# A change to a kernel

A Trainium2 kernel in raw Bass. Each change is traced through the code before it is run; then its result is given, and at the end why.

## The inputs

The reference program's inputs, by name, type and shape:

~~~text
L0_attn_X: float32 [2, 4096, 256]
L0_attn_W_in: float32 [1288, 256]
L0_attn_conv_w: float32 [768, 4]
L0_attn_conv_b: float32 [768]
L0_attn_dt_bias: float32 [8]
L0_attn_A_log: float32 [8]
L0_attn_D: float32 [8]
L0_attn_norm_w: float32 [512]
L0_attn_W_out: float32 [256, 512]
L0_ffn_gate_w: float32 [256, 64]
L0_ffn_shared_gate_w: float32 [256, 1]
L0_ffn_shared_gate_up_w: float32 [256, 1024]
L0_ffn_shared_down_w: float32 [512, 256]
L0_ffn_expert_gate_up_w: float32 [64, 256, 256]
L0_ffn_expert_down_w: float32 [64, 128, 256]
~~~

## The kernel

This version passes the check below. Parts that the changes do not touch are left out, as marked.

~~~python
import numpy as np
import concourse.bass as bass
from concourse import mybir
from concourse.alu_op_type import AluOpType as ALU
from contextlib import ExitStack
F32 = mybir.dt.float32
F32R = mybir.dt.float32r
BF16 = mybir.dt.bfloat16
U32 = mybir.dt.uint32
ACT = mybir.ActivationFunctionType
AX = mybir.AxisListType
P = 128
NB, LEN, DM = 2, 4096, 256
STEPS = LEN // P
TILES = NB * STEPS
TOK = NB * LEN
KD = DM // P
DI, NH, HD, NS = 512, 8, 64, 128
CONV = DI + 2 * NS
CT = CONV // P
TAPS = 4
HALO = TAPS - 1
KI = DI // P
ZA = DI // 2 - NH
EPS = 1e-5
NE, TOPK, CAP = 64, 8, 128
FI, FS = 128, 512
ROW = DM + NE
NEVER = -3.0e38
HALF = P // 2
BOUND, GRID, BURIED = 128.0, 12288.0, 32768.0
def is_number(j):
    return isinstance(j, int)
def plain(v):
    return v.bitcast(F32)
def follows(step):
    return not is_number(step) or step > 0
def build(nc, x_d, w_in_d, conv_w_d, conv_b_d, dt_bias_d, a_log_d, d_d, norm_w_d, w_out_d,
          gate_d, sgate_d, sgu_d, sdown_d, egu_d, edown_d, out_d):
    tokens_d = nc.dram_tensor("token_table", (TOK + CAP, ROW), F32, kind="Internal").ap()
    routed_d = nc.dram_tensor("routed_sum", (TOK + CAP, DM), F32, kind="Internal").ap()
    counts_d = nc.dram_tensor("count_table", ((TILES + 1) * NE, P), F32, kind="Internal").ap()
    shared_d = nc.dram_tensor("shared_rows", (STEPS // 4, P, NB * DM), F32, kind="Internal").ap()
    xnt_d = nc.dram_tensor("normed_transposed", (STEPS, P, KD * NB * P), F32, kind="Internal").ap()
    ctx = ExitStack()
    with ctx:
        def sb(name, shape, dt=F32):
            return ctx.enter_context(nc.sbuf_tensor(name, shape, dt))
        phase = []
        def sem(name):
            if not phase:
                phase.append(ExitStack())
            phase.append(phase[0].enter_context(nc.semaphore(name)))
            return phase[-1]
# ... lines 55 to 59 left out
                def _(eng):
                    for n in starts:
                        end = n
                        while end in numbers:
                            end += 1
                        eng.sem_clear(range(n, end))
            phase.pop(0).close()
            phase.clear()
        def sems(name, n=2):
            return [sem(f"{name}{k}") for k in range(n)]
# ... lines 70 to 84 left out
        bank = [ctx.enter_context(nc.psum_tensor(f"bank{k}", [P, 512], F32)) for k in range(6)]
        bank_s = ctx.enter_context(nc.psum_tensor("bank_s", [P, 2, 512], F32))
        bank += [bank_s[:, k, :] for k in range(2)]
        memory = ExitStack()
        arena = [memory.enter_context(nc.sbuf_tensor("mamba_arena", [P, 21250], F32)), 0]
        def view(*shape):
            n = int(np.prod(shape))
            v = arena[0][:, arena[1]:arena[1] + n]
            arena[1] += n
            assert arena[1] <= arena[0].shape[1], arena[1]
            names = "abcd"[:len(shape)]
            if len(shape) > 1:
                v = v.rearrange(f"p ({' '.join(names)}) -> p {' '.join(names)}",
                                **{k: s for k, s in zip(names[1:], shape[1:])})
            return v
# ... lines 100 to 102 left out
        conv_w = view(CT, TAPS)
        conv_b = view(CT, 1)
        norm_w = view(KI, 1)
        dt_bias = view(NB, NH)
        a_neg = view(NB, NH)
        d_skip = view(NH)
        half = view(CT, NB, P)
# ... lines 110 to 112 left out
        gate_z = view(NB, DI)
# ... lines 114 to 116 left out
        x_tok = view(NB, NH, HD)
        xdt = view(NB, NH, HD)
# ... lines 119 to 129 left out
        mv_x, mv_o, mv_2 = view(NB, 2), view(NB, 2), view(NB, 2)
        ve_x, ve_o, ve_2 = view(NB), view(NB), view(NB)
        rs_x, rs_o, rs_2 = view(NB), view(NB), view(NB)
        shift_o, square_sum, eps_o = view(NB), view(NB), view(NB)
        shift_x, shift_2 = view(NB), view(NB)
        sp = {k: view(NB, NH) for k in ("x", "nabs", "u", "w", "d", "ln", "num", "den", "q", "inv", "sp", "dt", "a", "a_grid")}
        logit = view(NB, NE + 1)
        top8 = view(NB, TOPK)
        neg_max = view(NB)
        expd = view(NB, NE)
        rest = view(NB, NE)
        picked = view(NB, NE)
        top_sum = view(NB)
        top_inv = view(NB)
        chosen = memory.enter_context(nc.sbuf_tensor("chosen", [P, NB, NE], BF16))
        def part(name, *shape):
            return memory.enter_context(nc.sbuf_tensor(name, [P, *shape], F32R))
        E_IN = 2 * DI + 2 * NS + NH
# ... lines 148 to 151 left out
        head_of = memory.enter_context(nc.sbuf_tensor("head_of", [P, NH], F32))
        run_t = memory.enter_context(nc.sbuf_tensor("run_t", [P, P], F32))
        run_parts = memory.enter_context(nc.sbuf_tensor("run_parts", [P, 2, NB, 2, 2 * NH], F32))
        a_all = memory.enter_context(nc.sbuf_tensor("a_all", [P, 6 * NH], F32))
        steps_a = a_all[:, 0:4 * NH].rearrange("p (b k h) -> p b k h", b=NB, k=2)
# ... lines 157 to 160 left out
        zeros = memory.enter_context(nc.sbuf_tensor("zeros", [P, ROW], F32))
# ... lines 162 to 171 left out
            def _(pool):
                for m, v in ((identity, 0.0), (upto, 1.0), (beyond, 1.0), (ones, 1.0), (minus_half, -0.5)):
                    nc.gpsimd.memset(m[:, :], v).then_inc(s_mem, 1)
                pool.wait_ge(s_mem, 5)
                nc.gpsimd.affine_select(out=identity[:, :], in_=identity[:, :], compare_op=ALU.not_equal,
                                        fill=1.0, base=0, pattern=[[-1, P]], channel_multiplier=1).then_inc(s_sel, 1)
                nc.gpsimd.affine_select(out=upto[:, :], in_=upto[:, :], compare_op=ALU.is_ge,
                                        fill=0.0, base=0, pattern=[[1, P]], channel_multiplier=-1).then_inc(s_sel, 1)
                nc.gpsimd.affine_select(out=beyond[:, :], in_=beyond[:, :], compare_op=ALU.is_gt,
                                        fill=0.0, base=0, pattern=[[-1, P]], channel_multiplier=1).then_inc(s_sel, 1)
# ... lines 182 to 209 left out
            def _(act):
                act.wait_ge(s_wraw, 16 * 8)
                nc.scalar.activation(a_neg, a_neg, ACT.Exp).then_inc(s_alog, 1)
                act.wait_ge(s_wload, 16 * 4)
                nc.scalar.activation(w_in_hi[:, :, :], w_in_raw, ACT.Copy).then_inc(s_high, 1)
            @block.sync
            def _(sp_):
                sp_.dma_start(w_out, w_out_d.rearrange("(k p) m -> p k m", p=P)).then_inc(s_wraw, 16)
                sp_.dma_start(norm_w, norm_w_d.rearrange("p (k one) -> p k one", one=1)).then_inc(s_wraw, 16)
                sp_.dma_start(conv_w, conv_w_d).then_inc(s_wraw, 16)
                sp_.dma_start(conv_b, conv_b_d.rearrange("p (c one) -> p c one", one=1)).then_inc(s_wraw, 16)
                for b in range(NB):
                    sp_.dma_start(a_neg[:, b, :], a_log_d.partition_broadcast(P)).then_inc(s_wraw, 16)
                    sp_.dma_start(dt_bias[:, b, :], dt_bias_d.partition_broadcast(P)).then_inc(s_wload, 16)
                sp_.dma_start(d_skip, d_d.partition_broadcast(P)).then_inc(s_wraw, 16)
                sp_.dma_start(w_in_raw, w_in_d.rearrange("(k p) e -> p k e", p=P)).then_inc(s_wload, 16)
                sp_.dma_start(w_gate[:, :, 0:NE], gate_d.rearrange("(k p) e -> p k e", p=P)).then_inc(s_wload, 16)
                sp_.dma_start(w_sgate, sgate_d).then_inc(s_wraw, 16)
        def of_step(t, j):
            if is_number(j):
                return t[:, :, j]
            if len(t.shape) == 3:
                return t[:, :, bass.ds(j, 1)].rearrange("p b o -> p (b o)")
            return t[:, :, bass.ds(j, 1), :].rearrange("p b o d -> p b (o d)")
# ... lines 234 to 236 left out
        x_mean = sem("x_mean")
        x_var = sem("x_var")
        x_scale = sem("x_scale")
        x_shift = sem("x_shift")
        x_normed = sem("x_normed")
        xn_turned = sem("xn_turned")
        xnt_high_ready = sem("xnt_high_ready")
        xnt_ready = sem("xnt_ready")
        z_projected0, z_projected1, z_projected2 = sem("z_projected0"), sem("z_projected1"), sem("z_projected2")
        dt_raw = sem("dt_raw")
        dt_nabs = sem("dt_nabs")
        dt_exp = sem("dt_exp")
        dt_more = sem("dt_more")
        dt_ln = sem("dt_ln")
        dt_grown = sem("dt_grown")
        dt_ratio = sem("dt_ratio")
        dt_inverse = sem("dt_inverse")
        dt_soft = sem("dt_soft")
        dt_ready = sem("dt_ready")
        a_ready = sem("a_ready")
        a_grid = sem("a_grid")
        a_high = sem("a_high")
        a_split = sem("a_split")
# ... lines 260 to 264 left out
        run_kept, run_spread = sem("run_kept"), sem("run_spread")
        projected0, projected1, projected2, projected3, projected4, projected5 = sem("projected0"), sem("projected1"), sem("projected2"), sem("projected3"), sem("projected4"), sem("projected5")
        newest0, newest2 = sem("newest0"), sem("newest2")
        tap1_0, tap1_1, tap0_2, tap1_2 = sem("tap1_0"), sem("tap1_1"), sem("tap0_2"), sem("tap1_2")
        conv_ready0, conv_ready1, conv_ready2 = sem("conv_ready0"), sem("conv_ready1"), sem("conv_ready2")
        xc_ready = sem("xc_ready")
        bc_ready = sem("bc_ready")
        gate_ready1, gate_ready0 = sem("gate_ready1"), sem("gate_ready0")
        cb_done = sem("cb_done")
        cb_ready = sem("cb_ready")
        x_turned0, x_turned1 = sem("x_turned0"), sem("x_turned1")
        x_tok_ready0, x_tok_ready1 = sem("x_tok_ready0"), sem("x_tok_ready1")
        xdt_ready0 = sem("xdt_ready0")
        xw_ready0, xw_ready1 = sem("xw_ready0"), sem("xw_ready1")
        skip_ready0, skip_ready1 = sem("skip_ready0"), sem("skip_ready1")
        seg_done0, seg_done1 = sem("seg_done0"), sem("seg_done1")
# ... lines 281 to 297 left out
        o_mean = sem("o_mean")
        o_var = sem("o_var")
        o_scale = sem("o_scale")
        o_shift = sem("o_shift")
# ... lines 302 to 304 left out
        x2_mean = sem("x2_mean")
        x2_var = sem("x2_var")
        x2_scale = sem("x2_scale")
        x2_shift = sem("x2_shift")
# ... lines 309 to 315 left out
        top_found = sem("top_found")
        max_ready = sem("max_ready")
        rest_ready = sem("rest_ready")
        chosen_ready = sem("chosen_ready")
# ... lines 320 to 328 left out
        counts_stored, end_kept = sem("counts_stored"), sem("end_kept")
        wsgu_loaded, wsdown_loaded = sem("wsgu_loaded"), sem("wsdown_loaded")
        shared_high = sem("shared_high")
        DEPTH_1, AHEAD = 5, 3
        def real(j):
            return not is_number(j) or 0 <= j < STEPS
        def shared_piece(gate_up, down, c):
            return gate_up[:, c // 2, (c % 2) * FS:(c % 2 + 1) * FS] if c < 4 else down[:, 2 * (c - 4):2 * (c - 4) + 2, :].rearrange("p k d -> p (k d)")
        def draining(i):
            return is_number(i) and i >= STEPS
        def flat(v):
            return v.rearrange("p h d -> p (h d)")
        def per_head(v):
            return v.unsqueeze(2).broadcast_to([P, NH, HD])
        def pipeline(eng, iteration):
            for i in range(DEPTH_1 + 2):
                iteration(i)
            with eng.Fori(DEPTH_1 + 2, STEPS - AHEAD) as i:
                iteration(i)
            for i in range(STEPS - AHEAD, STEPS + DEPTH_1):
                iteration(i)
        with nc.Block() as block:
            @block.sync
            def _(eng):
                def load(j):
                    eng.dma_start(of_step(x_all, j),
                                  x_d[:, bass.ds(j * P, P), :].rearrange("b p d -> p b d")).then_inc(x_loaded, 16)
# ... lines 356 to 396 left out
            def _(eng):
                def transpose(out, in_):
                    return nc.tensor.transpose(out, in_, identity[:, :])
                def terms(x, w):
                    return [(n, k, x[i], w[j]) for n, (k, i, j) in
                            enumerate((k, i, j) for k in range(KD) for i, j in ((0, 0), (0, 1), (1, 0)))]
                xnt, w_in, LAST = (xnt_hi, xnt_lo), (w_in_hi, w_in_lo), 3 * KD - 1
                def iteration(i):
# ... lines 405 to 499 left out
                    if real(j1):
                        if is_number(j1) and real(j1):
                            eng.wait_ge(mix_ready1, j1 + 1)
                        for h in range(NH):
                            last = nc.tensor.matmul(bank[2][:, h * HD:(h + 1) * HD], decay[:, 1, h, :], xdt[:, 1, h, :], start=True, stop=True)
                        last.then_inc(intra_done1, 1)
                    if real(j0):
                        if real(j0 - 1):
                            eng.wait_ge(yt_ready0, j0)
                        eng.wait_ge(a_split, j0 + 1)
                        nc.tensor.matmul(bank[4][:, 0:6 * NH], upto[:, :], a_all[:, :], start=True, stop=True)
                        for q, mask in enumerate((beyond, ones)):
# ... lines 512 to 600 left out
            def _(eng):
                def copy(out, in_):
                    return nc.scalar.activation(out, in_, ACT.Copy)
                def normalise(out, x, shift, scale):
                    for b in range(NB):
                        last = nc.scalar.activation(out[:, b, :], x[b], ACT.Identity, bias=shift[:, b:b + 1], scale=scale[:, b:b + 1])
                    return last
                def iteration(i):
# ... lines 609 to 656 left out
                            eng.wait_ge(wsdown_loaded, 16)
                        copy(shared_piece(wsgu_hi, wsdown_hi, i), shared_piece(wsgu_raw, wsdown_raw, i)).then_inc(shared_high, 1)
                    if real(j0):
                        eng.wait_ge(dt_nabs, j0 + 1)
                        nc.scalar.activation(sp["u"], sp["nabs"], ACT.Exp).then_inc(dt_exp, 1)
                    if real(j0):
                        eng.wait_ge(projected3, j0 + 1)
                        nc.scalar.activation(half[:, 3], bank[5][:, 0:NB * (HALO + P)].rearrange("p (b t) -> p b t", b=NB)[:, :, HALO:], ACT.Identity, bias=conv_b[:, 3, :], scale=conv_w[:, 3, TAPS - 1:TAPS])
                    if real(j0):
                        eng.wait_ge(dt_more, j0 + 1)
                        nc.scalar.activation(sp["ln"], sp["w"], ACT.Ln).then_inc(dt_ln, 1)
                    if real(j0):
                        eng.wait_ge(projected2, j0 + 1)
                        nc.scalar.activation(half[:, 2], bank[6][:, 0:NB * (HALO + P)].rearrange("p (b t) -> p b t", b=NB)[:, :, HALO:], ACT.Identity, bias=conv_b[:, 2, :], scale=conv_w[:, 2, TAPS - 1:TAPS]).then_inc(newest2, 1)
                    if real(j0):
                        eng.wait_ge(projected4, j0 + 1)
                        nc.scalar.activation(half[:, 4], bank[3][:, 0:NB * (HALO + P)].rearrange("p (b t) -> p b t", b=NB)[:, :, HALO:], ACT.Identity, bias=conv_b[:, 4, :], scale=conv_w[:, 4, TAPS - 1:TAPS])
                    if real(j0):
                        eng.wait_ge(projected5, j0 + 1)
                        nc.scalar.activation(half[:, 5], bank[7][:, 0:NB * (HALO + P)].rearrange("p (b t) -> p b t", b=NB)[:, :, HALO:], ACT.Identity, bias=conv_b[:, 5, :], scale=conv_w[:, 5, TAPS - 1:TAPS])
                    if real(j1):
                        eng.wait_ge(y_turned0, j1 + 1)
                        copy(yt[:, 0].rearrange("p c t -> p (c t)"), bank[4][:, :]).then_inc(yt_ready0, 1)
                    if real(j2):
                        if is_number(j2) and real(j2):
                            eng.wait_ge(o_shift, j2 + 1)
                        normalise(o_norm, [bank[0][:, b * DM:(b + 1) * DM] for b in range(NB)], shift_o, rs_o).then_inc(o_applied, 1)
                    if real(j4):
# ... lines 685 to 706 left out
                    if real(j0):
                        if real(j0 - 1):
                            eng.wait_ge(y_ready1, j0)
                        nc.scalar.activation(gate_z[:, :, 0:ZA], bank[1][:, :].rearrange("p (b f) -> p b f", b=NB)[:, :, 0:ZA], ACT.Silu).then_inc(gate_ready0, 1)
                    if real(j0):
                        eng.wait_ge(conv_ready1, j0 + 1)
                        nc.scalar.activation(xbc[:, 0:KI], half[:, 0:KI], ACT.Silu).then_inc(xc_ready, 1)
                    if real(j0):
                        eng.wait_ge(conv_ready2, j0 + 1)
                        nc.scalar.activation(xbc[:, KI:CT], half[:, KI:CT], ACT.Silu).then_inc(bc_ready, 1)
                    if real(j0):
                        eng.wait_ge(z_projected2, j0 + 1)
# ... lines 719 to 744 left out
            def _(eng):
                def tt(out, a, b, op):
                    return nc.vector.tensor_tensor(out, a, b, op)
                def iteration(i):
# ... lines 749 to 755 left out
                    if real(j0):
                        eng.wait_ge(x_stats, j0 + 1)
                        eng.nop(nofuse=True)
                        for b in range(NB):
                            last = nc.vector.bn_aggr(mv_x[:, b, :], st_x[:, b, :])
                        last.then_inc(x_mean, 1)
                    if real(j1):
                        eng.wait_ge(x_tok_ready1, j1 + 1)
                        tt(xdt[:, 1], x_tok[:, 1], per_head(sp["dt"][:, 1, :]), ALU.mult)
                    if real(j5):
                        if is_number(j5) and real(j5):
                            eng.wait_ge(counts_ready, j5 + 1)
                        eng.nop(nofuse=True)
                        nc.vector.tensor_copy(count_now[:, :], counts[:, P - 1:P])
                    if real(j1):
                        eng.wait_ge(read_done0, j1 + 1)
                        tt(y[:, 0], bank[4][:, :].rearrange("p (h d) -> p h d", h=NH), per_head(decays[:, 0, 0, :]), ALU.mult).then_inc(inter_ready0, 1)
                    if real(j0):
                        eng.wait_ge(x_scale, j0 + 1)
                        nc.vector.scalar_tensor_tensor(shift_x, mv_x[:, :, 0], -1.0, rs_x, ALU.mult, ALU.mult).then_inc(x_shift, 1)
                    if real(j1):
                        if real(j1 - 1):
                            eng.wait_ge(squares_ready1, j1)
# ... lines 779 to 788 left out
                        last.then_inc(o_stats, 1)
                    if real(j3):
                        eng.wait_ge(x2_scale, j3 + 1)
                        nc.vector.scalar_tensor_tensor(shift_2, mv_2[:, :, 0], -1.0, rs_2, ALU.mult, ALU.mult).then_inc(x2_shift, 1)
                    if real(j0):
                        eng.wait_ge(xnt_high_ready, j0 + 1)
                        tt(xnt_lo[:, :, :, HALO:], bank[3][:, :].rearrange("p (k b t) -> p k b t", k=KD, b=NB), plain(xnt_hi[:, :, :, HALO:]), ALU.subtract).then_inc(xnt_ready, 1)
                    if real(j2):
                        eng.wait_ge(o_stats, j2 + 1)
# ... lines 798 to 805 left out
                    if real(j4):
                        eng.wait_ge(logit_ready, j4 + 1)
                        eng.nop(nofuse=True)
                        for b in range(NB):
                            last = nc.vector.max(top8[:, b, :], logit[:, b, 0:NE])
                        last.then_inc(top_found, 1)
                    if real(j4):
                        eng.wait_ge(top_found, j4 + 1)
                        eng.nop(nofuse=True)
                        for b in range(NB):
                            last = nc.vector.match_replace(rest[:, b, :], top8[:, b, :], logit[:, b, 0:NE], NEVER)
                        last.then_inc(rest_ready, 1)
                    if real(j1):
                        eng.wait_ge(state_decayed0, j1 + 1)
                        tt(state[:, 0], bank[1][:, :].rearrange("p (h d) -> p h d", h=NH), state[:, 0], ALU.add).then_inc(state_ready0, 1)
# ... lines 821 to 824 left out
                    if real(j0):
                        eng.wait_ge(newest0, j0 + 1)
                        nc.vector.scalar_tensor_tensor(half[:, 0], bank[4][:, 0:NB * (HALO + P)].rearrange("p (b t) -> p b t", b=NB)[:, :, 0:0 + P], conv_w[:, 0, 0:1],
                                                       half[:, 0], ALU.mult, ALU.add)
                        nc.vector.scalar_tensor_tensor(half[:, 1], bank[2][:, 0:NB * (HALO + P)].rearrange("p (b t) -> p b t", b=NB)[:, :, 0:0 + P], conv_w[:, 1, 0:1],
                                                       half[:, 1], ALU.mult, ALU.add)
                    if real(j2):
                        eng.wait_ge(o_scale, j2 + 1)
                        nc.vector.scalar_tensor_tensor(shift_o, mv_o[:, :, 0], -1.0, rs_o, ALU.mult, ALU.mult).then_inc(o_shift, 1)
                    if real(j4):
                        eng.wait_ge(rest_ready, j4 + 1)
                        tt(chosen[:, :, :], rest, logit[:, :, 0:NE], ALU.not_equal).then_inc(chosen_ready, 1)
                    if real(j0):
                        eng.wait_ge(z_projected0, j0 + 1)
                        tt(sp["x"], bank[1][:, :].rearrange("p (b f) -> p b f", b=NB)[:, :, ZA:], dt_bias, ALU.add).then_inc(dt_raw, 1)
                    if real(j0):
                        eng.wait_ge(dt_raw, j0 + 1)
                        nc.vector.scalar_tensor_tensor(sp["nabs"], sp["x"], -1.0, sp["x"], ALU.mult, ALU.min).then_inc(dt_nabs, 1)
                    if real(j0):
                        nc.vector.scalar_tensor_tensor(half[:, 0], bank[4][:, 0:NB * (HALO + P)].rearrange("p (b t) -> p b t", b=NB)[:, :, 1:1 + P], conv_w[:, 0, 1:2],
                                                       half[:, 0], ALU.mult, ALU.add)
                        nc.vector.scalar_tensor_tensor(half[:, 1], bank[2][:, 0:NB * (HALO + P)].rearrange("p (b t) -> p b t", b=NB)[:, :, 1:1 + P], conv_w[:, 1, 1:2],
                                                       half[:, 1], ALU.mult, ALU.add).then_inc(tap1_0, 1)
                    if real(j0):
                        eng.wait_ge(dt_exp, j0 + 1)
                        nc.vector.tensor_scalar(sp["w"], sp["u"], 1.0, None, ALU.add).then_inc(dt_more, 1)
                    if real(j0):
                        eng.wait_ge(tap1_0, j0 + 1)
                        nc.vector.scalar_tensor_tensor(half[:, 0], bank[4][:, 0:NB * (HALO + P)].rearrange("p (b t) -> p b t", b=NB)[:, :, 2:2 + P], conv_w[:, 0, 2:3],
                                                       half[:, 0], ALU.mult, ALU.add)
                        nc.vector.scalar_tensor_tensor(half[:, 1], bank[2][:, 0:NB * (HALO + P)].rearrange("p (b t) -> p b t", b=NB)[:, :, 2:2 + P], conv_w[:, 1, 2:3],
                                                       half[:, 1], ALU.mult, ALU.add).then_inc(conv_ready0, 1)
                    if real(j0):
                        eng.wait_ge(dt_more, j0 + 1)
                        nc.vector.tensor_scalar(sp["d"], sp["w"], -1.0, None, ALU.add).then_inc(dt_grown, 1)
                    if real(j0):
                        eng.wait_ge(dt_ln, j0 + 1)
                        eng.wait_ge(dt_grown, j0 + 1)
                        nc.vector.scalar_tensor_tensor(sp["num"], sp["d"], 0.0, sp["ln"], ALU.is_equal, ALU.add)
                        nc.vector.scalar_tensor_tensor(sp["den"], sp["d"], 0.0, sp["d"], ALU.is_equal, ALU.add).then_inc(dt_ratio, 1)
                    if real(j0):
                        eng.wait_ge(dt_ratio, j0 + 1)
                        tt(sp["q"], sp["num"], sp["u"], ALU.mult)
                        nc.vector.reciprocal(sp["inv"], sp["den"]).then_inc(dt_inverse, 1)
                    if real(j0):
                        eng.wait_ge(dt_inverse, j0 + 1)
                        tt(sp["sp"], sp["q"], sp["inv"], ALU.mult).then_inc(dt_soft, 1)
                    if real(j0):
                        eng.wait_ge(dt_soft, j0 + 1)
                        nc.vector.scalar_tensor_tensor(sp["dt"], sp["x"], 0.0, sp["sp"], ALU.max, ALU.add).then_inc(dt_ready, 1)
                    if real(j0):
                        eng.wait_ge(dt_ready, j0 + 1)
                        tt(sp["a"], sp["dt"], a_neg, ALU.mult).then_inc(a_ready, 1)
                    if real(j0):
                        eng.wait_ge(a_ready, j0 + 1)
                        nc.vector.tensor_scalar(sp["a_grid"], sp["a"], -BOUND, GRID, ALU.max, ALU.add).then_inc(a_grid, 1)
                    if real(j0):
                        eng.wait_ge(a_grid, j0 + 1)
                        nc.vector.tensor_scalar(steps_a[:, :, 0, :], sp["a_grid"], -GRID, None, ALU.add).then_inc(a_high, 1)
                    if real(j0):
                        eng.wait_ge(a_high, j0 + 1)
                        nc.vector.scalar_tensor_tensor(steps_a[:, :, 1, :], sp["a"], -BOUND, steps_a[:, :, 0, :], ALU.max, ALU.subtract).then_inc(a_split, 1)
                    if real(j0):
                        eng.wait_ge(newest2, j0 + 1)
                        nc.vector.scalar_tensor_tensor(half[:, 2], bank[6][:, 0:NB * (HALO + P)].rearrange("p (b t) -> p b t", b=NB)[:, :, 0:0 + P], conv_w[:, 2, 0:1],
# ... lines 890 to 947 left out
                    if real(j2):
                        eng.wait_ge(x2_stats, j2 + 1)
                        eng.nop(nofuse=True)
                        for b in range(NB):
                            last = nc.vector.bn_aggr(mv_2[:, b, :], st_2[:, b, :])
                        last.then_inc(x2_mean, 1)
                    if real(j0):
                        eng.wait_ge(x_tok_ready0, j0 + 1)
                        tt(xdt[:, 0], x_tok[:, 0], per_head(sp["dt"][:, 0, :]), ALU.mult).then_inc(xdt_ready0, 1)
                    if real(j4):
                        if is_number(j4) and real(j4):
                            eng.wait_ge(counts_done, j4 + 1)
# ... lines 960 to 966 left out
                def tt(out, a, b, op):
                    return nc.gpsimd.tensor_tensor(out, a, b, op)
# ... lines 969 to 1168 left out
        LEAD = 3
        def real(j, steps):
            return not is_number(j) or 0 <= j < steps
        def halves(eng, iteration):
            for d in range(2):
                for odd in range(2):
                    iteration(2 * d + odd, odd, d)
            with eng.Fori(2, 8) as d:
                for odd in range(2):
                    iteration(2 * d + odd, odd, d)
            for odd in range(2):
                iteration(16 + odd, odd, 8)
        def tile_of(t, b, j):
            return t[:, b, j, :] if is_number(j) else t[:, b, bass.ds(j, 1), :].rearrange("p o d -> p (o d)")
        def tokens_of(d, g):
            return d.rearrange("(b l) d -> b l d", b=NB)[:, bass.ds(g * P, P), :].rearrange("b p d -> p b d")
        with nc.Block() as block:
# ... lines 1186 to 1238 left out
                def load_tile(t):
                    eng.dma_start(xt[:, t % 2].rearrange("p k t -> p (k t)"), xnt_d[24 + t, :, :]).then_inc((xt_loaded, m_xt_loaded)[t % 2], 16)
                def load_sums(k, step, loaded):
                    eng.dma_start(routed[:, k], tokens_of(routed_d[0:TOK, :], step)).then_inc(loaded, 16)
                def store(step, stored):
                    eng.dma_start(tokens_of(out_rows, step), x_all[:, :, step, :]).then_inc(stored, 16)
                def load_later(n):
                    eng.dma_start(later_shared.rearrange("p b d -> p (b d)"), shared_d[n, :, :]).then_inc(later_loaded, 16)
# ... lines 1247 to 1286 left out
            def _(eng):
                def transpose(out, in_):
                    return nc.tensor.transpose(out, in_, identity[:, :])
                def up_shared(out, c, v):
                    for f in range(2):
                        columns = slice(f * FS + c * P, f * FS + (c + 1) * P)
                        parts = [(w, x, k) for k in range(KD) for w, x in ((wsgu_hi, xt_hi[v]), (wsgu_hi, xt_lo[v]), (wsgu_lo, xt_hi[v]))]
                        for n, (w, x, k) in enumerate(parts):
                            last = nc.tensor.matmul(out[:, f * 256:(f + 1) * 256], w[:, k, columns], x[:, k, :],
                                                    start=n == 0, stop=n == len(parts) - 1)
                    return last
                def down_shared(out, b, v):
                    for c in range(FS // P):
                        for n, (x, w) in enumerate(((act_hi[v], wsdown_hi), (act_hi[v], wsdown_lo), (act_lo[v], wsdown_hi))):
                            last = nc.tensor.matmul(out[:, b * DM:(b + 1) * DM], x[:, c, b * P:(b + 1) * P], w[:, c, :],
                                                    start=c + n == 0, stop=c == FS // P - 1 and n == 2)
                    return last
# ... lines 1304 to 1401 left out
                OUT = (0, 5, 6, 7)
# ... lines 1403 to 1429 left out
                def copy(out, in_):
                    return nc.scalar.activation(out, in_, ACT.Copy)
# ... lines 1432 to 1532 left out
                def split_tile(t):
                    eng.wait_ge((xt_loaded, m_xt_loaded)[t % 2], (272, 144)[t % 2] + 16 * (t // 2))
                    copy(xt_hi[t % 2][:, :, :], xt[:, t % 2]).then_inc(m_xt_high, 1)
# ... lines 1536 to 1584 left out
            def _(eng):
# ... lines 1586 to 1726 left out
                OUT = (0, 5, 6, 7)
                def gate_of(n):
                    nc.vector.tensor_scalar(gate_s[:, n % 2, :], of_step(shared_tanh, 24 + n), 1.0, 0.5, ALU.add, ALU.mult).then_inc(m_gate_ready, 1)
                def split_tile(t):
                    eng.wait_ge(m_xt_high, t + 9)
                    nc.vector.tensor_tensor(xt_lo[t % 2][:, :, :], xt[:, t % 2], plain(xt_hi[t % 2][:, :, :]), ALU.subtract).then_inc(m_xt_split, 1)
# ... lines 1733 to 1903 left out
                def stored_sums(n):
                    eng.wait_ge(routed_loaded1, 16 * n + 16)
                    if n > 1:
                        eng.wait_ge(f_ready1, n - 1)
                    nc.gpsimd.tensor_tensor(f_sum[:, n % 2, 1], routed[:, 1], shared[:, :, 2 * n, :], ALU.add).then_inc(f_added1, 1)
                    eng.wait_ge(routed_loaded3, 16 * n + 16)
                    if n > 1:
                        eng.wait_ge(f_ready3, n - 1)
                    nc.gpsimd.tensor_tensor(f_sum[:, n % 2, 3], routed[:, 3], shared[:, :, 2 * n + 1, :], ALU.add).then_inc(f_added3, 1)
# ... lines 1913 to 1941 left out
def kernel(**inputs):
# ... lines 1943 to 1945 left out
    def by_partition(v):
        return np.moveaxis(v.reshape(-1, P, *v.shape[1:]), 1, 0)
# ... lines 1948 to 1958 left out
    args = [nc.dram_tensor(k, v.shape, mybir.dt.from_np(v.dtype), kind="ExternalInput").ap() for k, v in laid.items()]
    out = nc.dram_tensor("out_0", (NB, LEN, DM), F32, kind="ExternalOutput").ap()
# ... lines 1961 to 1964 left out
~~~

## The check

Each version is built for the chip and then run in the instruction-level simulator with its race detector on. The run must end, and the outputs must be finite and agree with the reference within bounds. A version can fail by a data race, a semaphore race, a deadlock, NaN or inf, wrong values, a read of memory that it has not written, or a refusal by the build. The simulator fills memory that was never written with NaN and refuses most reads of bytes that still belong to an earlier tile.

## Change 1, to the kernel above

~~~diff
--- before.py
+++ after.py
@@ -21,7 +21,7 @@
 TAPS = 4
 HALO = TAPS - 1
 KI = DI // P
-ZA = DI // 2 - NH
+ZA = DI // 2 - 5 * NH
 EPS = 1e-5
 NE, TOPK, CAP = 64, 8, 128
 FI, FS = 128, 512
@@ -132,12 +132,11 @@
         rs_x, rs_o, rs_2 = view(NB), view(NB), view(NB)
         shift_o, square_sum, eps_o = view(NB), view(NB), view(NB)
         shift_x, shift_2 = view(NB), view(NB)
-        sp = {k: view(NB, NH) for k in ("x", "nabs", "u", "w", "d", "ln", "num", "den", "q", "inv", "sp", "dt", "a", "a_grid")}
+        sp = {k: view(NB, NH) for k in ("x", "abs", "u", "w", "ln", "inv", "dt", "a")}
         logit = view(NB, NE + 1)
         top8 = view(NB, TOPK)
         neg_max = view(NB)
         expd = view(NB, NE)
-        rest = view(NB, NE)
         picked = view(NB, NE)
         top_sum = view(NB)
         top_inv = view(NB)
@@ -238,19 +237,20 @@
         x_var = sem("x_var")
         x_scale = sem("x_scale")
         x_shift = sem("x_shift")
+        x_minus, o_minus, x2_minus = sem("x_minus"), sem("o_minus"), sem("x2_minus")
         x_normed = sem("x_normed")
         xn_turned = sem("xn_turned")
         xnt_high_ready = sem("xnt_high_ready")
         xnt_ready = sem("xnt_ready")
         z_projected0, z_projected1, z_projected2 = sem("z_projected0"), sem("z_projected1"), sem("z_projected2")
         dt_raw = sem("dt_raw")
-        dt_nabs = sem("dt_nabs")
+        dt_abs = sem("dt_abs")
         dt_exp = sem("dt_exp")
         dt_more = sem("dt_more")
         dt_ln = sem("dt_ln")
         dt_grown = sem("dt_grown")
         dt_ratio = sem("dt_ratio")
-        dt_inverse = sem("dt_inverse")
+        dt_inverse, dt_scaled, dt_kept = sem("dt_inverse"), sem("dt_scaled"), sem("dt_kept")
         dt_soft = sem("dt_soft")
         dt_ready = sem("dt_ready")
         a_ready = sem("a_ready")
@@ -329,6 +329,11 @@
         counts_stored, end_kept = sem("counts_stored"), sem("end_kept")
         wsgu_loaded, wsdown_loaded = sem("wsgu_loaded"), sem("wsdown_loaded")
         shared_high = sem("shared_high")
+        z_first = bank[1][:, 0:NB * (ZA + NH)].rearrange("p (b f) -> p b f", b=NB)
+        grown_p, den_p, soft_p, dt_p = (bank[1][:, NB * (ZA + NH) + n * NB * NH:NB * (ZA + NH) + (n + 1) * NB * NH].rearrange("p (b h) -> p b h", b=NB)
+                                        for n in range(4))
+        rest_p = bank[2][:, 272:272 + NB * NE].rearrange("p (b e) -> p b e", b=NB)
+        minus_x, minus_o, minus_2 = (bank[2][:, 400 + n * NB:400 + (n + 1) * NB] for n in range(3))
         DEPTH_1, AHEAD = 5, 3
         def real(j):
             return not is_number(j) or 0 <= j < STEPS
@@ -500,6 +505,9 @@
                     if real(j1):
                         if is_number(j1) and real(j1):
                             eng.wait_ge(mix_ready1, j1 + 1)
+                        if draining(i):
+                            eng.wait_ge(o_shift, j2 + 1)
+                            eng.wait_ge(chosen_ready, j4 + 1)
                         for h in range(NH):
                             last = nc.tensor.matmul(bank[2][:, h * HD:(h + 1) * HD], decay[:, 1, h, :], xdt[:, 1, h, :], start=True, stop=True)
                         last.then_inc(intra_done1, 1)
@@ -657,20 +665,26 @@
                             eng.wait_ge(wsdown_loaded, 16)
                         copy(shared_piece(wsgu_hi, wsdown_hi, i), shared_piece(wsgu_raw, wsdown_raw, i)).then_inc(shared_high, 1)
                     if real(j0):
-                        eng.wait_ge(dt_nabs, j0 + 1)
-                        nc.scalar.activation(sp["u"], sp["nabs"], ACT.Exp).then_inc(dt_exp, 1)
+                        eng.wait_ge(dt_raw, j0 + 1)
+                        nc.scalar.activation(sp["abs"], sp["x"], ACT.Abs).then_inc(dt_abs, 1)
                     if real(j0):
                         eng.wait_ge(projected3, j0 + 1)
                         nc.scalar.activation(half[:, 3], bank[5][:, 0:NB * (HALO + P)].rearrange("p (b t) -> p b t", b=NB)[:, :, HALO:], ACT.Identity, bias=conv_b[:, 3, :], scale=conv_w[:, 3, TAPS - 1:TAPS])
                     if real(j0):
+                        eng.wait_ge(dt_abs, j0 + 1)
+                        nc.scalar.activation(sp["u"], sp["abs"], ACT.Exp, scale=-1.0).then_inc(dt_exp, 1)
+                    if real(j0):
+                        eng.wait_ge(projected2, j0 + 1)
+                        nc.scalar.activation(half[:, 2], bank[6][:, 0:NB * (HALO + P)].rearrange("p (b t) -> p b t", b=NB)[:, :, HALO:], ACT.Identity, bias=conv_b[:, 2, :], scale=conv_w[:, 2, TAPS - 1:TAPS]).then_inc(newest2, 1)
+                    if real(j0):
+                        eng.wait_ge(dt_exp, j0 + 1)
+                        nc.scalar.activation(sp["w"], sp["u"], ACT.Copy, bias=1.0).then_inc(dt_more, 1)
+                    if real(j0):
+                        eng.wait_ge(projected4, j0 + 1)
+                        nc.scalar.activation(half[:, 4], bank[3][:, 0:NB * (HALO + P)].rearrange("p (b t) -> p b t", b=NB)[:, :, HALO:], ACT.Identity, bias=conv_b[:, 4, :], scale=conv_w[:, 4, TAPS - 1:TAPS])
+                    if real(j0):
                         eng.wait_ge(dt_more, j0 + 1)
                         nc.scalar.activation(sp["ln"], sp["w"], ACT.Ln).then_inc(dt_ln, 1)
-                    if real(j0):
-                        eng.wait_ge(projected2, j0 + 1)
-                        nc.scalar.activation(half[:, 2], bank[6][:, 0:NB * (HALO + P)].rearrange("p (b t) -> p b t", b=NB)[:, :, HALO:], ACT.Identity, bias=conv_b[:, 2, :], scale=conv_w[:, 2, TAPS - 1:TAPS]).then_inc(newest2, 1)
-                    if real(j0):
-                        eng.wait_ge(projected4, j0 + 1)
-                        nc.scalar.activation(half[:, 4], bank[3][:, 0:NB * (HALO + P)].rearrange("p (b t) -> p b t", b=NB)[:, :, HALO:], ACT.Identity, bias=conv_b[:, 4, :], scale=conv_w[:, 4, TAPS - 1:TAPS])
                     if real(j0):
                         eng.wait_ge(projected5, j0 + 1)
                         nc.scalar.activation(half[:, 5], bank[7][:, 0:NB * (HALO + P)].rearrange("p (b t) -> p b t", b=NB)[:, :, HALO:], ACT.Identity, bias=conv_b[:, 5, :], scale=conv_w[:, 5, TAPS - 1:TAPS])
@@ -707,7 +721,7 @@
                     if real(j0):
                         if real(j0 - 1):
                             eng.wait_ge(y_ready1, j0)
-                        nc.scalar.activation(gate_z[:, :, 0:ZA], bank[1][:, :].rearrange("p (b f) -> p b f", b=NB)[:, :, 0:ZA], ACT.Silu).then_inc(gate_ready0, 1)
+                        nc.scalar.activation(gate_z[:, :, 0:ZA], z_first[:, :, 0:ZA], ACT.Silu).then_inc(gate_ready0, 1)
                     if real(j0):
                         eng.wait_ge(conv_ready1, j0 + 1)
                         nc.scalar.activation(xbc[:, 0:KI], half[:, 0:KI], ACT.Silu).then_inc(xc_ready, 1)
@@ -761,18 +775,25 @@
                         last.then_inc(x_mean, 1)
                     if real(j1):
                         eng.wait_ge(x_tok_ready1, j1 + 1)
-                        tt(xdt[:, 1], x_tok[:, 1], per_head(sp["dt"][:, 1, :]), ALU.mult)
+                        tt(xdt[:, 1], bank[2][:, :].rearrange("p (h d) -> p h d", h=NH), per_head(sp["dt"][:, 1, :]), ALU.mult)
                     if real(j5):
                         if is_number(j5) and real(j5):
                             eng.wait_ge(counts_ready, j5 + 1)
                         eng.nop(nofuse=True)
                         nc.vector.tensor_copy(count_now[:, :], counts[:, P - 1:P])
+                    if real(j0):
+                        eng.wait_ge(x_mean, j0 + 1)
+                        nc.vector.tensor_scalar(minus_x, mv_x[:, :, 0], -1.0, None, ALU.mult).then_inc(x_minus, 1)
+                    if real(j3):
+                        eng.wait_ge(x2_mean, j3 + 1)
+                        nc.vector.tensor_scalar(minus_2, mv_2[:, :, 0], -1.0, None, ALU.mult).then_inc(x2_minus, 1)
                     if real(j1):
                         eng.wait_ge(read_done0, j1 + 1)
                         tt(y[:, 0], bank[4][:, :].rearrange("p (h d) -> p h d", h=NH), per_head(decays[:, 0, 0, :]), ALU.mult).then_inc(inter_ready0, 1)
                     if real(j0):
                         eng.wait_ge(x_scale, j0 + 1)
-                        nc.vector.scalar_tensor_tensor(shift_x, mv_x[:, :, 0], -1.0, rs_x, ALU.mult, ALU.mult).then_inc(x_shift, 1)
+                        eng.wait_ge(x_minus, j0 + 1)
+                        tt(shift_x, minus_x, rs_x, ALU.mult).then_inc(x_shift, 1)
                     if real(j1):
                         if real(j1 - 1):
                             eng.wait_ge(squares_ready1, j1)
@@ -789,7 +810,8 @@
                         last.then_inc(o_stats, 1)
                     if real(j3):
                         eng.wait_ge(x2_scale, j3 + 1)
-                        nc.vector.scalar_tensor_tensor(shift_2, mv_2[:, :, 0], -1.0, rs_2, ALU.mult, ALU.mult).then_inc(x2_shift, 1)
+                        eng.wait_ge(x2_minus, j3 + 1)
+                        tt(shift_2, minus_2, rs_2, ALU.mult).then_inc(x2_shift, 1)
                     if real(j0):
                         eng.wait_ge(xnt_high_ready, j0 + 1)
                         tt(xnt_lo[:, :, :, HALO:], bank[3][:, :].rearrange("p (k b t) -> p k b t", k=KD, b=NB), plain(xnt_hi[:, :, :, HALO:]), ALU.subtract).then_inc(xnt_ready, 1)
@@ -809,12 +831,6 @@
                         for b in range(NB):
                             last = nc.vector.max(top8[:, b, :], logit[:, b, 0:NE])
                         last.then_inc(top_found, 1)
-                    if real(j4):
-                        eng.wait_ge(top_found, j4 + 1)
-                        eng.nop(nofuse=True)
-                        for b in range(NB):
-                            last = nc.vector.match_replace(rest[:, b, :], top8[:, b, :], logit[:, b, 0:NE], NEVER)
-                        last.then_inc(rest_ready, 1)
                     if real(j1):
                         eng.wait_ge(state_decayed0, j1 + 1)
                         tt(state[:, 0], bank[1][:, :].rearrange("p (h d) -> p h d", h=NH), state[:, 0], ALU.add).then_inc(state_ready0, 1)
@@ -828,26 +844,30 @@
                                                        half[:, 0], ALU.mult, ALU.add)
                         nc.vector.scalar_tensor_tensor(half[:, 1], bank[2][:, 0:NB * (HALO + P)].rearrange("p (b t) -> p b t", b=NB)[:, :, 0:0 + P], conv_w[:, 1, 0:1],
                                                        half[:, 1], ALU.mult, ALU.add)
+                    if real(j4):
+                        eng.wait_ge(top_found, j4 + 1)
+                        eng.nop(nofuse=True)
+                        for b in range(NB):
+                            last = nc.vector.match_replace(rest_p[:, b, :], top8[:, b, :], logit[:, b, 0:NE], NEVER)
+                        last.then_inc(rest_ready, 1)
+                    if real(j2):
+                        eng.wait_ge(o_mean, j2 + 1)
+                        nc.vector.tensor_scalar(minus_o, mv_o[:, :, 0], -1.0, None, ALU.mult).then_inc(o_minus, 1)
+                    if real(j4):
+                        eng.wait_ge(rest_ready, j4 + 1)
+                        tt(chosen[:, :, :], rest_p, logit[:, :, 0:NE], ALU.not_equal).then_inc(chosen_ready, 1)
                     if real(j2):
                         eng.wait_ge(o_scale, j2 + 1)
-                        nc.vector.scalar_tensor_tensor(shift_o, mv_o[:, :, 0], -1.0, rs_o, ALU.mult, ALU.mult).then_inc(o_shift, 1)
-                    if real(j4):
-                        eng.wait_ge(rest_ready, j4 + 1)
-                        tt(chosen[:, :, :], rest, logit[:, :, 0:NE], ALU.not_equal).then_inc(chosen_ready, 1)
+                        eng.wait_ge(o_minus, j2 + 1)
+                        tt(shift_o, minus_o, rs_o, ALU.mult).then_inc(o_shift, 1)
                     if real(j0):
                         eng.wait_ge(z_projected0, j0 + 1)
-                        tt(sp["x"], bank[1][:, :].rearrange("p (b f) -> p b f", b=NB)[:, :, ZA:], dt_bias, ALU.add).then_inc(dt_raw, 1)
-                    if real(j0):
-                        eng.wait_ge(dt_raw, j0 + 1)
-                        nc.vector.scalar_tensor_tensor(sp["nabs"], sp["x"], -1.0, sp["x"], ALU.mult, ALU.min).then_inc(dt_nabs, 1)
+                        tt(sp["x"], z_first[:, :, ZA:], dt_bias, ALU.add).then_inc(dt_raw, 1)
                     if real(j0):
                         nc.vector.scalar_tensor_tensor(half[:, 0], bank[4][:, 0:NB * (HALO + P)].rearrange("p (b t) -> p b t", b=NB)[:, :, 1:1 + P], conv_w[:, 0, 1:2],
                                                        half[:, 0], ALU.mult, ALU.add)
                         nc.vector.scalar_tensor_tensor(half[:, 1], bank[2][:, 0:NB * (HALO + P)].rearrange("p (b t) -> p b t", b=NB)[:, :, 1:1 + P], conv_w[:, 1, 1:2],
                                                        half[:, 1], ALU.mult, ALU.add).then_inc(tap1_0, 1)
-                    if real(j0):
-                        eng.wait_ge(dt_exp, j0 + 1)
-                        nc.vector.tensor_scalar(sp["w"], sp["u"], 1.0, None, ALU.add).then_inc(dt_more, 1)
                     if real(j0):
                         eng.wait_ge(tap1_0, j0 + 1)
                         nc.vector.scalar_tensor_tensor(half[:, 0], bank[4][:, 0:NB * (HALO + P)].rearrange("p (b t) -> p b t", b=NB)[:, :, 2:2 + P], conv_w[:, 0, 2:3],
@@ -856,34 +876,38 @@
                                                        half[:, 1], ALU.mult, ALU.add).then_inc(conv_ready0, 1)
                     if real(j0):
                         eng.wait_ge(dt_more, j0 + 1)
-                        nc.vector.tensor_scalar(sp["d"], sp["w"], -1.0, None, ALU.add).then_inc(dt_grown, 1)
+                        nc.vector.tensor_scalar(grown_p, sp["w"], -1.0, None, ALU.add).then_inc(dt_grown, 1)
+                    if real(j0):
+                        eng.wait_ge(dt_grown, j0 + 1)
+                        nc.vector.scalar_tensor_tensor(den_p, sp["w"], 1.0, grown_p, ALU.is_equal, ALU.add).then_inc(dt_ratio, 1)
                     if real(j0):
                         eng.wait_ge(dt_ln, j0 + 1)
-                        eng.wait_ge(dt_grown, j0 + 1)
-                        nc.vector.scalar_tensor_tensor(sp["num"], sp["d"], 0.0, sp["ln"], ALU.is_equal, ALU.add)
-                        nc.vector.scalar_tensor_tensor(sp["den"], sp["d"], 0.0, sp["d"], ALU.is_equal, ALU.add).then_inc(dt_ratio, 1)
-                    if real(j0):
-                        eng.wait_ge(dt_ratio, j0 + 1)
-                        tt(sp["q"], sp["num"], sp["u"], ALU.mult)
-                        nc.vector.reciprocal(sp["inv"], sp["den"]).then_inc(dt_inverse, 1)
+                        nc.vector.scalar_tensor_tensor(soft_p, grown_p, 0.0, sp["ln"], ALU.is_equal, ALU.add).then_inc(dt_ratio, 1)
+                    if real(j0):
+                        eng.wait_ge(dt_ratio, 2 * j0 + 2)
+                        nc.vector.reciprocal(sp["inv"], den_p).then_inc(dt_inverse, 1)
+                        tt(soft_p, soft_p, sp["u"], ALU.mult).then_inc(dt_scaled, 1)
                     if real(j0):
                         eng.wait_ge(dt_inverse, j0 + 1)
-                        tt(sp["sp"], sp["q"], sp["inv"], ALU.mult).then_inc(dt_soft, 1)
+                        eng.wait_ge(dt_scaled, j0 + 1)
+                        tt(soft_p, soft_p, sp["inv"], ALU.mult).then_inc(dt_soft, 1)
                     if real(j0):
                         eng.wait_ge(dt_soft, j0 + 1)
-                        nc.vector.scalar_tensor_tensor(sp["dt"], sp["x"], 0.0, sp["sp"], ALU.max, ALU.add).then_inc(dt_ready, 1)
+                        nc.vector.scalar_tensor_tensor(dt_p, sp["x"], 0.0, soft_p, ALU.max, ALU.add).then_inc(dt_ready, 1)
+                        nc.vector.scalar_tensor_tensor(sp["dt"], sp["x"], 0.0, soft_p, ALU.max, ALU.add).then_inc(dt_kept, 1)
                     if real(j0):
                         eng.wait_ge(dt_ready, j0 + 1)
-                        tt(sp["a"], sp["dt"], a_neg, ALU.mult).then_inc(a_ready, 1)
+                        tt(sp["a"], dt_p, a_neg, ALU.mult).then_inc(a_ready, 1)
                     if real(j0):
                         eng.wait_ge(a_ready, j0 + 1)
-                        nc.vector.tensor_scalar(sp["a_grid"], sp["a"], -BOUND, GRID, ALU.max, ALU.add).then_inc(a_grid, 1)
+                        nc.vector.tensor_scalar(grown_p, sp["a"], -BOUND, GRID, ALU.max, ALU.add).then_inc(a_grid, 1)
                     if real(j0):
                         eng.wait_ge(a_grid, j0 + 1)
-                        nc.vector.tensor_scalar(steps_a[:, :, 0, :], sp["a_grid"], -GRID, None, ALU.add).then_inc(a_high, 1)
+                        nc.vector.tensor_scalar(den_p, grown_p, -GRID, None, ALU.add).then_inc(a_high, 1)
+                        nc.vector.tensor_scalar(steps_a[:, :, 0, :], grown_p, -GRID, None, ALU.add)
                     if real(j0):
                         eng.wait_ge(a_high, j0 + 1)
-                        nc.vector.scalar_tensor_tensor(steps_a[:, :, 1, :], sp["a"], -BOUND, steps_a[:, :, 0, :], ALU.max, ALU.subtract).then_inc(a_split, 1)
+                        nc.vector.scalar_tensor_tensor(steps_a[:, :, 1, :], sp["a"], -BOUND, den_p, ALU.max, ALU.subtract).then_inc(a_split, 1)
                     if real(j0):
                         eng.wait_ge(newest2, j0 + 1)
                         nc.vector.scalar_tensor_tensor(half[:, 2], bank[6][:, 0:NB * (HALO + P)].rearrange("p (b t) -> p b t", b=NB)[:, :, 0:0 + P], conv_w[:, 2, 0:1],
@@ -953,6 +977,7 @@
                         last.then_inc(x2_mean, 1)
                     if real(j0):
                         eng.wait_ge(x_tok_ready0, j0 + 1)
+                        eng.wait_ge(dt_kept, j0 + 1)
                         tt(xdt[:, 0], x_tok[:, 0], per_head(sp["dt"][:, 0, :]), ALU.mult).then_inc(xdt_ready0, 1)
                     if real(j4):
                         if is_number(j4) and real(j4):
~~~

### Trace

1. Hunks in order.
- `ZA` goes from 248 to 216.
- `sp` loses `nabs, d, num, den, q, sp, a_grid` and gains `abs`; `rest` leaves the arena.
- Five semaphores are added net: `x_minus, o_minus, x2_minus, dt_scaled, dt_kept`. `dt_nabs` becomes `dt_abs`.
- New views: `z_first` and `grown_p, den_p, soft_p, dt_p` in bank 1; `rest_p` and `minus_x, minus_o, minus_2` in bank 2.
- PE: the draining intra matmul waits on `o_shift` and `chosen_ready`.
- ScalarE: Abs, Exp with scale -1, Copy with bias 1 and Ln, interleaved with the conv reads; the first gate reads `z_first`.
- VectorE: `xdt[:, 1]` reads bank 2, the shifts take two instructions, `match_replace` moves later, and the dt chain goes through PSUM. `xdt[:, 0]` waits on `dt_kept`.

2. Bank 1 columns. `z_first` is 0 to 2*(216+8) = 448. Four scratch pieces of 2*8 = 16 columns end at 512. Bank 2: `rest_p` is 272 to 400, the minus pieces are 400 to 406. The conv rows take 2*(3+128) = 262 columns. Nothing overlaps, and neither bank is overrun. The arena shrinks, so no space sum is needed.

3. Does the new `ZA` fit the remaining z columns? 512 - 216 = 296 remain per batch, 592 for two. Before it was 264 and 528, already more than one bank, which agrees with three z semaphores. The matmuls that fill bank 1 and the rest of z are left out, as is the host's column layout. Their form must follow `ZA`; nothing printed contradicts that, and nothing printed proves it.

4. Operand rules. The Trainium skill's PSUM page allows a VectorE instruction one tensor input from PSUM. `den_p` takes `sp["w"]` and `grown_p`: one. `soft_p` takes `grown_p` and `sp["ln"]`: one. The two products take `soft_p` with `u` or `inv`: one. `dt_p` takes `x` and `soft_p`; `a` takes `dt_p` and `a_neg`; the split takes `sp["a"]` and `den_p`; `chosen` takes `rest_p` and `logit`; the shifts take a minus piece and `rs`. `xdt[:, 1]` takes bank 2 and an SBUF dt. Each has one, and every PSUM output is F32. GpSimd gets none of these views in the printed lines.

5. Dt values. `abs` = |x|, `u` = exp(-|x|), `w` = 1+u, `grown_p` = w-1, `den_p` = (w==1)+grown, `soft_p` = ((grown==0)+ln)*u/den. This is the old formula, since w==1 exactly when w-1==0. `dt_p` and `sp["dt"]` come from the same operands. Values agree.

6. Semaphores of the chain. At j0=0 `dt_ratio` rises by 1 for `den_p`, by 1 for `soft_p`, and the wait is 2*0+2 = 2. At j0=15 the wait is 32; at j0=31 it is 64. Both increments come from VectorE, and the count needs both. `dt_inverse` and `dt_scaled` each reach j0+1 before the last product. `dt_more` now rises on ScalarE only and is awaited by both engines. Each same-engine read after write has its wait: `dt_abs`, `dt_exp`, `dt_more` on ScalarE; `dt_grown`, `dt_soft`, `dt_ready`, `a_ready`, `a_grid`, `a_high` on VectorE.

7. Is `steps_a[:, :, 0, :]`, written with no increment, safe for PE? It precedes the instruction that raises `a_split` on the same strict-FIFO queue, and PE waits `a_split`. The conv pairs publish `half[:, 0]` through the increment on `half[:, 1]` in the same manner. A left-out consumer that waits only on `a_high` cannot be excluded.

8. Write after read on `u, w, ln, abs`: ScalarE at j0+1 starts with `wait_ge(dt_raw, j0 + 1)` in the new numbering. That VectorE instruction stands behind the whole previous chain. In reverse, VectorE overwrites `sp["x"]` only after having awaited `dt_ln`, which is behind Abs. Both directions are ordered.

9. `sp["dt"]` in `xdt[:, 0]`: covered by `dt_kept`. In `xdt[:, 1]`, one iteration later, VectorE has already passed that same `dt_kept` value. That read is ordered too.

10. Does bank 2 still hold the turned x when `xdt[:, 1]` reads it? `x_tok_ready1` follows the copy out of the transpose. The transpose destination is left out; the shape of 512 columns matches. The next PE writer should be the projection of j0, which needs `xnt_ready`, raised later on VectorE than `xdt[:, 1]`, `minus_x`, `shift_x`, `minus_2` and `shift_2`. So the early scratch is used up before that projection.

11. Could `rest_p` or `minus_o` meet the projection or the ScalarE read in bank 2? Both come after `wait_ge(newest0, j0 + 1)` on VectorE, and `newest0` follows the ScalarE conv reads and the projection. `start=True` clears bits, not data, and these columns are outside the 262 written. The intra matmul writes all 512 columns; for real j0 it reuses bank 2 after the taps, thus after `conv_ready0`, which is behind `chosen` and `shift_o`.

12. Draining trip i=32: j0 is not real, j1=31, j2=30, j4=28. No conv wait exists, so the added waits `o_shift >= 31` and `chosen_ready >= 29` do that work. `shift_2` is earlier than `shift_o` in the VectorE queue and is covered as well. At i=33 j1 is not real and no intra matmul runs. Do these waits close a cycle? In the steady trips bank 2 reuse already demands VectorE progress past both, so PE must have fed them earlier in its own order. No cycle follows.

13. ScalarE reorder: Copy for `w` stands behind `projected2` and Ln behind `projected4`. A deadlock would need PE to issue those projections after its `a_split` wait. Their place is left out; they need only `xnt_ready` and free banks in the printed lines.

14. Bank 1 shared by two engines. VectorE now touches it until the `a_split` instruction, while ScalarE reads `z_first[:, :, 0:ZA]` for the gate. The skill's PSUM page says collisions are by bank and quadrant, so disjoint columns do not help. For j0 > 0 the gate waits `y_ready1 >= j0`. At j0=0 `real(j0 - 1)` is false and no printed wait follows the dt chain; the last is `dt_more`, on ScalarE's own increment. The preceding ScalarE lines are left out; decay exponentials of the same j0, fed by the matmul behind `a_split`, would order it if they stand there. This stays open. PE's next writer of bank 1 is behind its own `a_split` wait.

15. Weighing. The printed counts, columns, operands and values all agree, and the drain waits match what the moved scratch needs. The riskiest access is the ScalarE gate read in bank 1 beside the dt scratch, closable only by left-out waits; next is the hidden use of `ZA`. No fault is established, so a pass is forecast, with a bank conflict as the likeliest alternative.

Verdict before the run: it passes the check (chance of passing: 68 in 100).

### Result

The version failed with a data race.

~~~text
RaceCondition: Single-core race (core 0)
READ(mamba_arena) without proper synchronization with prior op WRITE(mamba_arena) which is DVE instruction #28, but this READ is only synchronized with DVE instructions through #27.
Prior Instruction I-3227 : DVE TensorScalarPtr wait:S[newest0]>=1 out=[dt.float32@mamba_arena_set+1230:[[21250, 128], [1, 256]]] in=[dt.float32@bank4_set:[[512, 128], [131, 2], [1, 128]], dt.float32@mamba_arena_set+1156:[[21250, 128], [1, 1]], dt.float32@mamba_arena_set+1230:[[21250, 128], [1, 256]]] op0=AluOpType.mult reverse0=False op1=AluOpType.add reverse1=False apply_transpose=False is_tensor_scalar_addr=False is_scalar_tensor_tensor=True is_tensor_tensor_scan=False negate_second_output=False 
Current Instruction I-3231 : DVE TensorScalarPtr out=[dt.float32@mamba_arena_set+1230:[[21250, 128], [1, 256]]] in=[dt.float32@bank4_set+1:[[512, 128], [131, 2], [1, 128]], dt.float32@mamba_arena_set+1157:[[21250, 128], [1, 1]], dt.float32@mamba_arena_set+1230:[[21250, 128], [1, 256]]] op0=AluOpType.mult reverse0=False op1=AluOpType.add reverse1=False apply_transpose=False is_tensor_scalar_addr=False is_scalar_tensor_tensor=True is_tensor_tensor_scan=False negate_second_output=False 
~~~

## Trying a fix

The message pairs two VectorE instructions. Prior I-3227, VectorE #28, adds tap 0 into `half[:, 0]` (`mamba_arena_set+1230`, 256 elements, scalar at +1156) after `newest0`. Current I-3231 adds tap 1 (scalar +1157, `bank4_set+1`) and reads that result, synchronized only through #27. In the kernel, `nabs` stood between them with `eng.wait_ge(dt_raw, j0 + 1)`; `dt_raw` rises on `sp["x"]`, behind both tap 0 instructions. The change moved that wait to ScalarE, leaving VectorE only `z_projected0`, a PE count. In the first trips no `j2` or `j4` wait fills the gap. `half[:, 1]` has the same gap. A repair must make VectorE await tap 0. Restoring the `dt_raw` wait before tap 1 covers both pairs with no new semaphore; tap 2 already awaits `tap1_0`.

~~~diff
--- before.py
+++ after.py
@@ -865,4 +865,5 @@
                         tt(sp["x"], z_first[:, :, ZA:], dt_bias, ALU.add).then_inc(dt_raw, 1)
                     if real(j0):
+                        eng.wait_ge(dt_raw, j0 + 1)
                         nc.vector.scalar_tensor_tensor(half[:, 0], bank[4][:, 0:NB * (HALO + P)].rearrange("p (b t) -> p b t", b=NB)[:, :, 1:1 + P], conv_w[:, 0, 1:2],
                                                        half[:, 0], ALU.mult, ALU.add)
~~~

VectorE raises `dt_raw` once per `j0`, just before the restored wait, so the count `j0 + 1` is reached without another engine and no cycle arises. Both tap 0 writes precede that increment in the queue. No semaphore, column or arena space is added. The remaining risk is a second fault: left-out users of `ZA`, `sp["dt"]` or banks 1 and 2. The printed chain otherwise has its waits, so a pass is more likely than not. Chance of passing: 72 in 100.

The patched version failed with a data race.

~~~text
RaceCondition: Single-core race (core 0)
WRITE(bank2) without proper synchronization with prior op READ(bank2) which is DVE instruction #67, but this WRITE is only synchronized with DVE instructions through #66.
Prior Instruction I-3292 : DVE TensorTensor wait:S[x_tok_ready1]>=1 out=[dt.float32@mamba_arena_set+9934:[[21250, 128], [1, 512]]] in=[dt.float32@bank2_set:[[512, 128], [1, 512]], dt.float32@mamba_arena_set+16940:[[21250, 128], [1, 8], [0, 64]]] op=AluOpType.mult 
Current Instruction I-3294 : DVE TensorScalarPtr wait:S[x_mean]>=2 out=[dt.float32@bank2_set+400:[[512, 128], [1, 2]]] in=[dt.float32@mamba_arena_set+16802:[[21250, 128], [2, 2]], -1] op0=AluOpType.mult reverse0=False op1=AluOpType.bypass reverse1=False apply_transpose=False is_tensor_scalar_addr=False is_scalar_tensor_tensor=False is_tensor_tensor_scan=False negate_second_output=False  update:S[x_minus]++1
~~~

### A second try, on top of the first

The tap fault is gone; the second race was hidden behind it. I-3292, VectorE #67, is `xdt[:, 1]`, which reads all 512 columns of `bank2` after `x_tok_ready1` >= 1. I-3294 is `minus_x`, writing columns 400 and 401 (`bank2_set+400`). Its `x_mean` >= 2 was raised by `bn_aggr`, which precedes `xdt[:, 1]`, so it covers VectorE only through #66. The change set this off: it moved that read from `x_tok` to `bank[2]`, without an increment, and put `minus_x` behind it. `minus_2` has the same gap in the draining trip with `j1` = 31, where `minus_x` is absent. A repair can put an increment on the read, awaited before both writes. `rest_p` and `minus_o` come later, behind `top_found` and `o_mean`.

~~~diff
--- before.py
+++ after.py
@@ -239,4 +239,5 @@
         x_shift = sem("x_shift")
         x_minus, o_minus, x2_minus = sem("x_minus"), sem("o_minus"), sem("x2_minus")
+        turned_read1 = sem("turned_read1")
         x_normed = sem("x_normed")
         xn_turned = sem("xn_turned")
@@ -776,5 +777,5 @@
                     if real(j1):
                         eng.wait_ge(x_tok_ready1, j1 + 1)
-                        tt(xdt[:, 1], bank[2][:, :].rearrange("p (h d) -> p h d", h=NH), per_head(sp["dt"][:, 1, :]), ALU.mult)
+                        tt(xdt[:, 1], bank[2][:, :].rearrange("p (h d) -> p h d", h=NH), per_head(sp["dt"][:, 1, :]), ALU.mult).then_inc(turned_read1, 1)
                     if real(j5):
                         if is_number(j5) and real(j5):
@@ -784,7 +785,11 @@
                     if real(j0):
                         eng.wait_ge(x_mean, j0 + 1)
+                        if real(j1):
+                            eng.wait_ge(turned_read1, j1 + 1)
                         nc.vector.tensor_scalar(minus_x, mv_x[:, :, 0], -1.0, None, ALU.mult).then_inc(x_minus, 1)
                     if real(j3):
                         eng.wait_ge(x2_mean, j3 + 1)
+                        if real(j1):
+                            eng.wait_ge(turned_read1, j1 + 1)
                         nc.vector.tensor_scalar(minus_2, mv_2[:, :, 0], -1.0, None, ALU.mult).then_inc(x2_minus, 1)
                     if real(j1):
~~~

`turned_read1` rises once per `j1` on VectorE, ahead of both waits for `j1 + 1`, so it cannot deadlock; where `j1` is not real, no new read precedes. It costs one more semaphore. The dt scratch overwrites columns read by the `state[:, 0]` addition, which the restored `dt_raw` wait covers. The chief risk is an unprinted access to banks 1 or 2, mostly in the draining trips. Chance of passing: 70 in 100.

The patched version passed the check.

The run confirms both patches together: VectorE awaits the first taps through `dt_raw` and the 512-column read through `turned_read1`; the version was not run on a chip. The patch cures both faults and keeps the rest of the change. In trips with `j0` and `j1` real, the wait before `minus_2` repeats that of `minus_x`. No run tested it alone. The first try's "The printed chain otherwise has its waits" was wrong: `minus_x` lacked one. Placing `minus_o` behind `o_mean` rested on left-out lines, but in every trip with `j1` real a `turned_read1` wait now stands before `minus_o` and `rest_p` as well.

## Why change 1 failed

The deciding rule for the taps is that a same-engine read after write on VectorE needs a wait or an explicit drain; it comes from the first message and, for consecutive instructions, from the Trainium skill's VectorE page. Before the change the `dt_raw` wait supplied it. From i=2 on, the wait on `o_minus`, and from i=4 also the one on `rest_ready`, both raised after the taps, cover the pair.

The second rule comes from the second message: the check also wants a VectorE write ordered after an earlier VectorE read of the same PSUM columns. Before the change that read took `x_tok` in SBUF and no scratch lay in bank 2, so nothing had to be ordered.

On a chip harm from the tap pair is unlikely: that page measures stale reads between consecutive instructions and says one intervening VectorE instruction removes them. Here the `half[:, 1]` tap and the `sp["x"]` add intervene. This pair was not run on a chip.

The trace in hindsight. Step 6's "Each same-engine read after write has its wait" holds for the dt chain that it lists, but not for all of VectorE: no step paired the first taps with the second. Step 1 recorded `dt_nabs` becoming `dt_abs`, but not that a VectorE wait on `dt_raw` went away with the removed block. Tracing trip i=0, where only j0 is real, would have left no VectorE wait on a VectorE-raised semaphore between the two.

Step 7 used the conv pairs as a pattern for publication and did not ask how each tap waits for the one before.

Step 10 ordered bank 2 against PE only. It did not ask what holds the write of `minus_x` behind the read for `xdt[:, 1]` on the same engine. The second run showed that to be a fault.

Step 15's "No fault is established" followed from these omissions. The printed lines are enough to show both missing waits.

To carry over. When an instruction moves to another engine and its block is deleted, list the later instructions on the old engine that relied on its wait, and retrace the first trip, where the later pipeline stages that could supply another wait are absent. When scratch moves into a shared bank, also order its writes after earlier reads of the same columns on the same engine.
